# A change to a kernel

A Trainium2 kernel in raw Bass. Each change is traced through the code before it is run; then its result is given, and at the end why.

## The kernel

This version passes the check below. Parts that the changes do not touch are left out, as marked.

~~~python
from contextlib import ExitStack
import numpy as np
import concourse.bass as bass
from concourse import mybir
F32 = mybir.dt.float32
F32R = mybir.dt.float32r
I32 = mybir.dt.int32
ALU = mybir.AluOpType
ACT = mybir.ActivationFunctionType
AX = mybir.AxisListType
P = 128
N = 6250
D = 256
HALVES = D // P
E_GNN = 106250
LAYERS = 3
EPS = 1e-5
TILES = -(-N // P)
NPAD = TILES * P
TAIL = N - (TILES - 1) * P
BATCH = 7
BATCHES = TILES // BATCH
SPLIT = BATCHES - 2
ROUTED = ((0, SPLIT * BATCH), (SPLIT * BATCH, TILES))
PAIRS = (BATCH + 1) // 2
CHUNKS = 4
GE = CHUNKS * P
GROUPS = -(-E_GNN // GE)
HALF_GROUPS = 4
SLOTS = HALF_GROUPS * CHUNKS
LOOPS = GROUPS // (2 * HALF_GROUPS)
HID_AT, OUT_AT, TURN_AT, KEEP_AT, ROWS_AT = 1, 3, 5, 4, 6
GROWS = GROUPS // 2
LAST_E = E_GNN - (GROUPS - 1) * GE
NODES_B = 2 * P
LAG = 3
FRONT = LAG * NODES_B
BLOCKS = LOOPS + 2
COLS = FRONT + NPAD + P
ARENA = TILES * (D + 2)
EXPERTS = 8
FF = 1024
FC = FF // P
CAP = -(-5 * N // (4 * EXPERTS))
CT = -(-CAP // P)
CAPP = CT * P
HALF_T = -(-CT // 2)
LAST_M = -(-(CAP - (CT - 1) * P) // 32) * 32
HALF_COLS = (HALF_T * P, (CT - HALF_T - 1) * P + LAST_M)
FINISH_AT = (1, 4, 8)
W_AT = 1
RPAIRS = CT // 2
ROW = D + 2
NO_SLOT = EXPERTS * CAPP
NEG_INF = float("-inf")
SLOW_STEPS = 2 + TILES * 6
assert TILES % BATCH == 0 and GROUPS % (2 * HALF_GROUPS) == 0
assert FRONT + N == (BLOCKS - 1) * NODES_B + TAIL
assert 0 < LAST_E < GE and GROWS <= P and CT % 2 == 0 and RPAIRS <= 4 and HALF_T * P <= 512
def gnn_moe_program(nc, t, out):
    with ExitStack() as ctx:
        def sb(name, shape, dt=F32):
            return ctx.enter_context(nc.sbuf_tensor(name, shape, dt))
        def sem(name):
            return ctx.enter_context(nc.semaphore(name))
        h_dram = [nc.dram_tensor(f"h_dram{i}", (FRONT + NPAD, D), F32, kind="Internal").ap() for i in range(LAYERS)]
        dispatch_dram = nc.dram_tensor("dispatch_dram", (EXPERTS * CAPP, ROW), F32, kind="Internal").ap()
        x_dram = nc.dram_tensor("x_dram", (NPAD, D), F32, kind="Internal").ap()
# ... lines 69 to 74 left out
        arena = sb("arena", [P, ARENA])
        tokens = arena[:, 0:TILES * ROW].rearrange("p (t d) -> p t d", d=ROW)
        at = 0
        def carve(words):
            nonlocal at
            at += words
            assert at <= ARENA
            return arena[:, at - words:at]
# ... lines 83 to 85 left out
        def carve_prep(dt=F32):
            return carve(2 * GE).bitcast(dt).rearrange("p (q e) -> p q e", q=2)
# ... lines 88 to 115 left out
        PARAMS = 1 + LAYERS * 6 + 2
        CONSTS = 14
        NVEC = VEC0 + LAYERS * 4 * HALVES
        vec_rows = arena[0:NVEC, ARENA - P:]
        assert prep0 + COLS <= ARENA - P and at <= ARENA - P
        vecs = sb("vecs", [P, NVEC])
# ... lines 122 to 132 left out
        ln_w = sb("ln_w", [P, 10, BATCH])
        TE = TILES * EXPERTS
        tok_i = sb("tok_i", [P, TILES], I32)
        exp_i = sb("exp_i", [P, TE], I32)
        route = sb("route", [P, 12, TILES])
        queued = sb("queued", [P, EXPERTS])
        scatter_idx = sb("scatter_idx", [P, TILES], I32)
        numbers = sb("numbers", [P, 2, CT], I32)
        weights = sb("weights", [P, 2, CT])
        W = HALVES * FF
        HM = 2 * FC * HALF_T * P
        agg_flat = agg[:, :, :].rearrange("p m n -> p (m n)")
        w_exp = agg_flat[:, 0:4 * W].rearrange("p (w o n) -> p w o n", w=2, o=2)
        at_bufT, at_y = 4 * W, 4 * W + 2 * HALVES * CAPP
        def as_parts(name, shape, at_byte):
            return nc.alloc_sbuf_tensor_at(name, shape, F32R, offset=at_byte)
        w_parts = as_parts("w_parts", [P, 2, 2, W], at_agg)
        bufT_parts = as_parts("bufT_parts", [P, 2, HALVES, CAPP], at_agg + 4 * at_bufT)
        hmid_parts = [as_parts(f"hmid_parts{n}", [P, 2, FC, HALF_T * P], at) for n, at in enumerate((at_x, at_arena))]
        y_out = agg_flat[:, at_y:at_y + CT * D].rearrange("p (c d) -> p c d", c=CT)
        hmid = [flat[:, 0:HM].rearrange("p (o f n) -> p o f n", o=2, f=FC) for flat in (x_flat, arena)]
# ... lines 154 to 159 left out
        def pair_tiles(p):
            return range(2 * p, min(2 * p + 2, BATCH))
        def tok_slot(p, n):
            q = p % 3
            assert FRONT >= 6 * P
            at = agg[:, q, 0:4 * P].rearrange("p (c w) -> p c w", w=D) if q < 2 else agg[:, :, 4 * P:6 * P]
            return at[:, 0:n, :]
        def pair_before(i, p):
            return PAIRS * i + (PAIRS if p == 0 else PAIRS + 1 if p == 3 else p + 1)
        nm_flat = nm[:, :, :].rearrange("p a b -> p (a b)")
        fm_flat = fm[:, :, :, :].rearrange("p a m b -> p (a m b)")
        def route_place(part, k):
            lo, hi = ROUTED[part]
            n = (hi - lo) * EXPERTS
            if part == 0:
                assert 7 * EXPERTS <= P
                return agg[:, 0, FRONT + k * n:FRONT + (k + 1) * n]
            return (nm_flat, fm_flat)[k // 4][:, k % 4 * n:(k % 4 + 1) * n]
        bank = [ctx.enter_context(nc.psum_tensor(f"bank{i}", [P, 512], F32)) for i in range(8)]
# ... lines 179 to 197 left out
        X_TILES = (range(0, 4), range(4, BATCH))
# ... lines 199 to 229 left out
        routed = sem("routed")
# ... lines 231 to 235 left out
        w_lo = [sem(f"w_lo{w}") for w in range(2)]
        b2_in = [sem(f"b2_in{i}") for i in range(2)]
        buf_in = [sem(f"buf_in{i}") for i in range(2)]
        bufT_turned = sem("bufT_turned")
        bufT_hi = sem("bufT_hi")
        bufT_copied = sem("bufT_copied")
        numbered = sem("numbered")
        f_summed = sem("f_summed")
        f_read = sem("f_read")
        f_split = sem("f_split")
        y_summed = sem("y_summed")
        y_added = sem("y_added")
        y_weighted = sem("y_weighted")
        fix = sem("fix")
        y_done = sem("y_done")
        y_cleared = sem("y_cleared")
        x_saved = sem("x_saved")
        xrow_in = [sem(f"xrow_in{c}") for c in range(CT)]
        out_prefilled = sem("out_prefilled")
        result_out = [sem(f"result_out{c}") for c in range(CT)]
        def gate(eng, semaphore, value):
            eng.wait_ge(semaphore, value)
            eng.sem_inc(gate_passed, 1)
        def queue_no(i, s):
            return (i, 1) if s == 0 else (i + 1, 0)
        def wgt(layer, which, k, m):
            return w_gnn[:, layer, which, k, m * P:(m + 1) * P]
        def vec(layer, which, m):
            c = VEC0 + (layer * 4 + which) * HALVES + m
            return vecs[:, c:c + 1]
        def places(is_short):
            if is_short:
                return short[0], short[1], nm[:, 2:3, :], bank[0:3]
            return hid, u_stage, nm[:, 0:2, :], bank[4:7]
        def x_into_agg(eng, copy, which, i):
            for j in X_TILES[which]:
                gate(eng, x_turned, i * BATCH + j + 1)
                copy(agg[:, :, bass.ds(FRONT + (i * BATCH + j) * P, P)],
                     bank[j][:, 0:D].rearrange("p (m n) -> p m n", m=HALVES)).then_inc(x_in_agg[which], 1)
        block = ctx.enter_context(nc.Block())
        @block.sync
        def _(sp):
            sp.wait_ge(cleared, 2)
            for flat, dst in ((t["dst"], dst_i), (t["src"], src_i)):
                sp.dma_start(dst[0:GROWS, 0, :],
                             flat[0:GROWS * GE].rearrange("(p e) -> p e", e=GE)).then_inc(edges_in, 16)
                sp.dma_start(dst[0:GROWS - 1, 1, :],
                             flat[GROWS * GE:(GROUPS - 1) * GE].rearrange("(p e) -> p e", e=GE)).then_inc(edges_in, 16)
                sp.dma_start(dst[GROWS - 1:GROWS, 1, 0:LAST_E],
                             flat[(GROUPS - 1) * GE:E_GNN].rearrange("(p e) -> p e", p=1)).then_inc(edges_in, 16)
            sp.wait_ge(cleared, 3)
            for i in range(BATCHES):
# ... lines 288 to 294 left out
            with sp.Fori(0, BATCHES) as i:
                for j in range(BATCH):
                    sp.wait_ge(x_normed, i * BATCH + j + 1)
                    sp.dma_start(h_dram[0][bass.ds(FRONT + (i * BATCH + j) * P, P), :], nm[:, j, :]).then_inc(stored[j], 16)
            def store_block(layer, i):
                sp.wait_ge(u_read, layer * BLOCKS + i + 2)
                sp.dma_start(h_dram[layer + 1][bass.ds(i * NODES_B, NODES_B), :].rearrange("(c p) d -> p c d", p=P),
                             places(False)[2]).then_inc(stored[0], 16)
            for layer in range(LAYERS - 1):
# ... lines 304 to 311 left out
                sp.dma_start(h_dram[layer + 1][(BLOCKS - 1) * NODES_B:(BLOCKS - 1) * NODES_B + P, :],
                             places(True)[2].rearrange("p c d -> p (c d)")).then_inc(stored[1], 16)
            def keep_batch(i, whole):
                gate(sp, h_read, i * PAIRS + 2 * PAIRS)
                here = bass.ds(i * BATCH * P, BATCH * P)
                batch = x_sb[:, bass.ds(i * BATCH, BATCH), :]
                sp.dma_start(x_dram[here, :].rearrange("(t p) d -> p t d", p=P), batch).then_inc(x_saved, 16)
                if whole:
                    sp.dma_start(out[here, :].rearrange("(t p) d -> p t d", p=P), batch).then_inc(out_prefilled, 16)
                for j in range(BATCH):
                    sp.wait_ge(tok_normed, i * BATCH + j + 1)
                    sp.dma_start(tokens[:, bass.ds(i * BATCH + j, 1), 0:D], nm[:, j:j + 1, :]).then_inc(tok_kept[j], 16)
# ... lines 324 to 330 left out
            def load_weights(w, e):
                src = t["L0_ffn_w1" if w == 0 else "L0_ffn_w2"]
                src = src[bass.ds(e, 1)] if not isinstance(e, int) else src[e:e + 1]
                c = HALVES if w == 0 else FC
                sp.dma_start(w_exp[:, w, 1, :].rearrange("p (c n) -> p c n", c=c),
                             src.rearrange("o (c p) n -> (o p) c n", p=P)).then_inc(w_in[w], 16)
            def load_b2(e, s):
                src = t["L0_ffn_b2"][bass.ds(e, 1), :] if not isinstance(e, int) else t["L0_ffn_b2"][e:e + 1, :]
                sp.dma_start(b2_rows[:, s], src.rearrange("o d -> (o d)").partition_broadcast(P)).then_inc(b2_in[s], 16)
            def load_buf(e, s):
                sp.dma_start(buf[:, s], dispatch_dram[bass.ds(e * CAPP, CAPP), :].rearrange(
                    "(c p) d -> p c d", p=P)).then_inc(buf_in[s], 16)
# ... lines 343 to 373 left out
        def _(pool):
# ... lines 375 to 429 left out
            for part, (lo, hi) in enumerate(ROUTED):
                pool.wait_ge(routed, part + 1)
                for j in range(BATCH):
                    pool.wait_ge(tok_kept[j], 16 * (hi // BATCH + 1))
# ... lines 434 to 441 left out
            def serve(i, s):
                e = 2 * i + s
                gate(pool, numbered, 2 * (e + 1))
                for c in range(CT):
                    if not (isinstance(e, int) and e == 0):
                        gate(pool, result_out[c], 16 * e)
                    pool.indirect_dma_start(
                        xrows[:, c, :], None, x_dram,
                        bass.IndirectOffsetOnAxis(ap=numbers[:, s, c:c + 1], axis=0)).then_inc(xrow_in[c], 16)
                for c in range(CT):
                    if c % 2 == 0:
                        gate(pool, y_done, e * RPAIRS + c // 2 + 1)
                    pool.indirect_dma_start(
                        out, bass.IndirectOffsetOnAxis(ap=numbers[:, s, c:c + 1], axis=0), xrows[:, c, :], None,
                        bounds_check=N - 1, oob_is_err=False).then_inc(result_out[c], 16)
            serve(0, 0)
            serve(0, 1)
            with pool.Fori(1, EXPERTS // 2) as i:
                for s in range(2):
                    serve(i, s)
        @block.scalar
        def _(act):
# ... lines 464 to 479 left out
            act.sem_inc(f_read, 4)
            def layer_norm_batch(i, nth, source, slot_free, done):
                act.wait_ge(ln_var, nth * BATCHES + i + 1)
                nc.scalar.activation(ln_w[:, 6, :], ln_w[:, 5, :], ACT.Sqrt).then_inc(ln_std, 1)
                gate(act, ln_ready, nth * BATCHES + i + 1)
                for j in range(BATCH):
                    slot_free(j)
                    nc.scalar.activation(nm[:, j:j + 1, :], source[:, bass.ds(i * BATCH + j, 1), :], ACT.Identity,
                                         bias=ln_w[:, 8, j:j + 1], scale=ln_w[:, 7, j:j + 1]).then_inc(done, 1)
            layer_norm_batch(0, 0, x_sb, lambda j: None, x_normed)
            with act.Fori(1, BATCHES) as i:
                def slot_free(j):
                    gate(act, stored[j], 16 * i)
                    gate(act, x_turned, (i - 1) * BATCH + j + 1)
# ... lines 494 to 501 left out
                def mlp_hid(b, size, is_short=False):
                    to, _, _, banks = places(is_short)
                    if not is_short:
                        gate(act, out_summed, b + 1)
                    gate(act, hid_summed, b + 1)
                    for m in range(HALVES):
                        ins = nc.scalar.activation(to[:, m, 0:size], banks[0][:, m * NODES_B:m * NODES_B + size], ACT.Relu,
                                                   bias=vec(layer, 0, m))
                    ins.then_inc(hid_ready, 1)
                def mlp_u(b, size, is_short=False):
                    _, to, _, banks = places(is_short)
                    if not is_short:
                        gate(act, u_kept, b + 1)
                        if layer < LAYERS - 1:
                            gate(act, u_turned, b + 1)
                    gate(act, out_summed, b + 2)
                    for m in range(HALVES):
                        ins = nc.scalar.activation(to[:, m, 0:size], banks[1][:, m * NODES_B:m * NODES_B + size], ACT.Relu,
                                                   bias=vec(layer, 1, m))
                    ins.then_inc(u_ready, 1)
# ... lines 522 to 558 left out
            for j in range(BATCH):
                act.wait_ge(stored[j], 16 * (BATCHES + (LAYERS - 1) * (BLOCKS - 1 if j == 0 else 1 if j == 1 else 0)))
            def h_norm(i):
                for m in range(HALVES):
                    ins = nc.scalar.activation(fm[:, :, m, :],
                                               agg[:, m, bass.ds(FRONT + i * BATCH * P, BATCH * P)].rearrange("p (j n) -> p j n", n=P),
                                               ACT.Identity, bias=bn_w[:, 4, m:m + 1], scale=bn_w[:, 3, m:m + 1])
                ins.then_inc(h_normed, 1)
            def tok_norm(i):
                def slot_free(j):
                    gate(act, tok_turned, i * PAIRS + j // 2 + 1)
                    gate(act, tok_kept[j], i * 16 + 16)
                layer_norm_batch(i, 1, x_sb, slot_free, tok_normed)
            def exponentials(part):
                act.wait_ge(exp_in, part + 1)
                nc.scalar.activation(route_place(part, 2), route_place(part, 1), ACT.Exp).then_inc(exp_done, 1)
# ... lines 575 to 581 left out
            exponentials(1)
            def hi_weights(w, e):
                gate(act, w_in[w], 16 * (e + 1))
                nc.scalar.copy(w_parts[:, w, 0, :], w_exp[:, w, 1, :]).then_inc(w_hi[w], 1)
            def weigh(s, e, c):
                gate(act, y_added, e * CT + c + 1 + 2)
                nc.scalar.activation(y_out[:, c, :], y_out[:, c, :], ACT.Copy, scale=weights[:, s, c:c + 1]).then_inc(y_weighted, 1)
            def expert(i, s, last=False):
                e = 2 * i + s
                for q in range(2 * FC):
                    n, f = q // FC, q % FC
                    if q % FC == 0:
                        gate(act, y_summed, e * CT) if not (isinstance(e, int) and e == 0) else None
                    gate(act, f_summed, e * 2 * FC + q + 1)
                    cols = HALF_COLS[n]
                    bias = vecs[:, bass.ds(e * FC + f, 1)] if not isinstance(e, int) else vecs[:, e * FC + f:e * FC + f + 1]
                    nc.scalar.activation(hmid_parts[n][:, 0, f, 0:cols], bank[q % 4][:, 0:cols], ACT.Relu, bias=bias)
                    nc.scalar.activation(hmid[n][:, 1, f, 0:cols], bank[q % 4][:, 0:cols], ACT.Relu, bias=bias).then_inc(f_read, 1)
                    if q == FC - 1:
                        hi_weights(1, e)
                for c in range(CT):
                    weigh(s, e, c)
                    if c == W_AT and not last:
                        hi_weights(0, e + 1)
            hi_weights(0, 0)
            act.wait_ge(y_cleared, 1)
            with act.Fori(0, EXPERTS // 2 - 1) as i:
                for s in range(2):
                    expert(i, s)
            expert(EXPERTS // 2 - 1, 0)
            expert(EXPERTS // 2 - 1, 1, True)
        @block.tensor
        def _(pe):
# ... lines 615 to 631 left out
            pe.wait_ge(tables_ready, 2)
            def turn_tile(src, j, done):
                for m in range(HALVES):
                    ins = pe.transpose(bank[j][:, m * P:(m + 1) * P], src(m), ident[:, :])
                ins.then_inc(done, 1)
            with pe.Fori(0, BATCHES) as i:
                for j in range(BATCH):
                    which = 0 if j in X_TILES[0] else 1
                    pe.wait_ge(x_in_agg[which], i * len(X_TILES[which]) + X_TILES[which].index(j) + 1)
                    pe.sem_inc(gate_passed, 1)
                    pe.wait_ge(x_normed, i * BATCH + j + 1)
# ... lines 643 to 649 left out
            for layer in range(LAYERS):
                width = D + 1 if layer == 0 else D
                def turn_partial(par, done):
                    if layer == 0:
                        pe.transpose(bank[2 + par][0:1, D:D + P], partial[:, par, D:D + 1], ident[:, :])
                    for m in range(HALVES):
                        ins = pe.transpose(bank[2 + par][:, m * P:(m + 1) * P], partial[:, par, m * P:(m + 1) * P], ident[:, :])
                    ins.then_inc(done, 1)
                def turn_sums(g, par):
                    pe.wait_ge(partial_copied, g + 1 + 2)
                    pe.sem_inc(gate_passed, 1)
                    gate(pe, added, g + 1)
                    turn_partial(par, sums_turned)
# ... lines 663 to 676 left out
                def mlp_second(idx, size, is_short=False):
                    b = layer * BLOCKS + idx
                    from_hid, _, _, banks = places(is_short)
                    gate(pe, hid_ready, b + 2)
                    if not is_short:
                        gate(pe, u_ready, b + 1)
                    for m in range(HALVES):
                        for k in range(HALVES):
                            ins = pe.matmul(banks[1][:, m * NODES_B:m * NODES_B + size], wgt(layer, 1, k, m), from_hid[:, k, 0:size],
                                            start=(k == 0), stop=(k == HALVES - 1))
                    ins.then_inc(out_summed, 1)
                def mlp_turn(idx, size, is_short=False):
                    b = layer * BLOCKS + idx
                    _, from_u, _, banks = places(is_short)
                    if layer < LAYERS - 1:
                        gate(pe, u_ready, b + 2)
                        if not is_short:
                            gate(pe, u_read, b + 1)
                        for c in range(size // P):
                            for m in range(HALVES):
                                ins = pe.transpose(banks[2][:, c * D + m * P:c * D + (m + 1) * P],
                                                   from_u[:, m, c * P:(c + 1) * P], ident[:, :])
                        ins.then_inc(u_turned, 1)
# ... lines 700 to 751 left out
            pe.wait_ge(wa_scaled, LAYERS - 1)
            def turn_pair(p, to, src, done):
                for n, j in enumerate(pair_tiles(p)):
                    for m in range(HALVES):
                        ins = pe.transpose(to[:, n * D + m * P:n * D + (m + 1) * P], src(j, m), ident[:, :])
                ins.then_inc(done, 1)
            def h_turn(i):
                pe.wait_ge(h_normed, i + 1)
                pe.sem_inc(gate_passed, 1)
                for p in range(PAIRS):
                    gate(pe, h_read, i * PAIRS + p + 1)
                    turn_pair(p, bank[p], lambda j, m: fm[:, j, m, :], h_turned)
            def score(i, meanwhile=None):
                def scores(p):
                    pe.wait_ge(tok_copied, i * PAIRS + p + 1 + PAIRS)
                    pe.sem_inc(gate_passed, 1)
                    tiles = pair_tiles(p)
                    for n, j in enumerate(tiles):
                        for m in range(HALVES):
                            ins = pe.matmul(bank[7][:, bass.ds((i * BATCH + j) * EXPERTS, EXPERTS)],
                                            tok_slot(p, len(tiles))[:, n, m * P:(m + 1) * P], gate_w[:, m, :],
                                            start=(m == 0), stop=(m == HALVES - 1))
                    ins.then_inc(tok_scored, 1)
                def turn_tokens(p):
                    gate(pe, tok_normed, i * BATCH + pair_tiles(p)[-1] + 1)
                    gate(pe, tok_copied, pair_before(i, p))
                    turn_pair(p, bank[4 + p % 3], lambda j, m: nm[:, j, m * P:(m + 1) * P], tok_turned)
# ... lines 779 to 786 left out
            def count(part):
                pe.wait_ge(chosen, part + 1)
                lo, hi = ROUTED[part]
                n = (hi - lo) * EXPERTS
                pe.matmul(bank[4][:, 0:n], upto[:, :], route_place(part, 4), start=True, stop=True).then_inc(counted, 1)
                pe.matmul(bank[5][:, 0:n], ones[:, :], route_place(part, 4), start=True, stop=True).then_inc(counted, 1)
                pe.wait_ge(routed, part + 1)
            h_turn(0)
            h_turn(1)
# ... lines 796 to 800 left out
            count(1)
            def turn_buf(i, s, c):
                gate(pe, bufT_copied, (2 * i + s) * CT + c + 1)
                for k in range(HALVES):
                    ins = pe.transpose(bank[6 + c % 2][:, k * P:(k + 1) * P], buf[:, s, c, k * P:(k + 1) * P], ident[:, :])
                ins.then_inc(bufT_turned, 1)
            def expert(i, s, last=False):
                e = 2 * i + s
                gate(pe, w_lo[0], e + 1)
                for q in range(2 * FC):
                    n, f = q // FC, q % FC
                    cols = HALF_COLS[n]
                    if f == 0:
                        gate(pe, bufT_copied, e * CT + (CT if n else HALF_T) + 2)
                    gate(pe, f_read, e * 2 * FC + q + 1)
                    for k in range(HALVES):
                        for a, b in ((0, 0), (0, 1), (1, 0)):
                            ins = pe.matmul(bank[q % 4][:, 0:cols],
                                            w_parts[:, 0, a, k * FF + f * P:k * FF + (f + 1) * P],
                                            bufT_parts[:, b, k, n * HALF_T * P:n * HALF_T * P + cols],
                                            start=(k == 0 and a + b == 0), stop=(k == HALVES - 1 and a == 1))
                    ins.then_inc(f_summed, 1)
                gate(pe, w_lo[1], e + 1)
                if not last:
                    ni, ns = queue_no(i, s)
                    gate(pe, buf_in[ns], 16 * (ni + 1))
                for c in range(CT):
                    if not last:
                        turn_buf(ni, ns, c)
                    n, at = c // HALF_T, c % HALF_T * P
                    if at == 0:
                        gate(pe, f_split, e * 2 * FC + (n + 1) * FC)
                    m = LAST_M if c == CT - 1 else P
                    gate(pe, y_added, e * CT + c + 1)
                    for f in range(FC):
                        for a, b in ((0, 0), (0, 1), (1, 0)):
                            ins = pe.matmul(bank[4 + c % 2][0:m, 0:D], hmid_parts[n][:, a, f, at:at + m],
                                            w_parts[:, 1, b, f * D:(f + 1) * D],
                                            start=(f == 0 and a + b == 0), stop=(f == FC - 1 and a == 1))
                    ins.then_inc(y_summed, 1)
            pe.wait_ge(buf_in[0], 16)
            for c in range(CT):
                turn_buf(0, 0, c)
            with pe.Fori(0, EXPERTS // 2 - 1) as i:
                for s in range(2):
                    expert(i, s)
            expert(EXPERTS // 2 - 1, 0)
            expert(EXPERTS // 2 - 1, 1, True)
        @block.vector
        def _(dve):
            steps = 0
            def link(ins):
                nonlocal steps
                steps += 1
                ins.then_inc(prep, 1)
                dve.wait_ge(prep, steps)
            dve.sem_inc(added, 2)
            dve.sem_inc(u_kept, 1)
# ... lines 859 to 864 left out
            G = slice(0, GROWS)
# ... lines 866 to 895 left out
            LN_STEPS = BATCH + 6
            def ln_stats(nb, j, tile):
                dve.bn_stats(ln_st[:, j, :], tile).then_inc(ln_steps, 1)
            def ln_finish(nb):
# ... lines 900 to 902 left out
                gate(dve, ln_steps, s0 + BATCH)
                dve.tensor_tensor(w(0), col(1), col(4), ALU.add).then_inc(ln_steps, 1)
                dve.tensor_tensor(w(1), col(1), col(4), ALU.subtract).then_inc(ln_steps, 1)
                dve.tensor_tensor(w(2), col(2), col(5), ALU.add).then_inc(ln_steps, 1)
# ... lines 907 to 915 left out
            def x_scales(i):
                for j in range(BATCH):
                    ln_stats(i, j, x_sb[:, bass.ds(i * BATCH + j, 1), :].rearrange("p a d -> p (a d)"))
                ln_finish(i)
# ... lines 920 to 934 left out
            for layer in range(LAYERS):
                def add_window(first, par, done):
                    if layer == 0:
                        counts = deg_row[0:1, bass.ds(first, P)]
                        dve.tensor_tensor(counts, counts, bank[2 + par][0:1, D:D + P], ALU.add)
                    window = agg[:, :, bass.ds(first, P)]
                    dve.tensor_tensor(window, window, bank[2 + par][:, 0:D].rearrange("p (m n) -> p m n", m=HALVES),
                                      ALU.add).then_inc(done, 1)
                def one_hots(g, gl, par):
                    dve.wait_ge(summed, g - 2 + 1 + 4)
                    dve.tensor_tensor(onehot[:, par], iota[:, :].unsqueeze(1).to_broadcast([P, CHUNKS, P]),
                                      rel_cols[:, bass.ds(gl * CHUNKS, CHUNKS)].unsqueeze(2).to_broadcast([P, CHUNKS, P]),
                                      ALU.is_equal).then_inc(onehot_ready, 1)
                def add_sums(g, gl, par):
                    first = dve.value_load(base_row[0:1, bass.ds(gl, 1)], min_val=0, max_val=N - 1)
                    gate(dve, added, g + 2)
                    gate(dve, sums_turned, g + 1 + 2)
                    add_window(FRONT + first, par, added)
                def mlp_keep(idx, size, real, is_short=False):
                    b = layer * BLOCKS + idx
                    u = places(is_short)[1]
                    gate(dve, u_ready, b + 2)
                    for m in range(HALVES):
                        dve.bn_stats(bn_st[:, m, bass.ds(idx, 1), :].rearrange("p a s -> p (a s)"), u[:, m, 0:real])
                    dve.tensor_copy(agg[:, :, bass.ds(idx * NODES_B, size)], u[:, :, 0:size]).then_inc(u_kept, 1)
                def mlp_rows(idx, size, is_short=False):
                    b = layer * BLOCKS + idx
                    _, _, to, banks = places(is_short)
                    if layer < LAYERS - 1:
                        if is_short:
                            gate(dve, stored[1], 16 * (BATCHES + layer))
                        else:
                            gate(dve, stored[0], 16 * (BATCHES + layer * (BLOCKS - 1) + idx))
                        gate(dve, u_turned, b + 2)
                        dve.tensor_copy(to.rearrange("p c d -> p (c d)"), banks[2][:, 0:size // P * D]).then_inc(u_read, 1)
# ... lines 970 to 1025 left out
                link(dve.tensor_tensor(bn_w[:, 5, :], bn_mv[:, :, 0], bn_w[:, 3, :], ALU.mult))
                dve.tensor_tensor(bn_w[:, 4, :], beta, bn_w[:, 5, :], ALU.subtract).then_inc(bn_ready, 1)
            def add_h(i):
                for p in range(PAIRS):
                    n = len(pair_tiles(p))
                    x_pair = x_sb[:, bass.ds(i * BATCH + 2 * p, n), :].rearrange("p a d -> p (a d)")
                    gate(dve, h_turned, i * PAIRS + p + 1)
                    dve.tensor_tensor(x_pair, x_pair, bank[p][:, 0:n * D], ALU.add).then_inc(h_read, 1)
                for j in range(BATCH):
                    gate(dve, h_read, i * PAIRS + j // 2 + 1 + PAIRS)
                    ln_stats(i + BATCHES, j, x_sb[:, bass.ds(i * BATCH + j, 1), :].rearrange("p a d -> p (a d)"))
                ln_finish(i + BATCHES)
            def copy_tokens(i):
                for p in range(PAIRS):
                    n = len(pair_tiles(p))
                    gate(dve, tok_turned, i * PAIRS + p + 1 + PAIRS)
                    gate(dve, tok_scored, pair_before(i, p))
                    dve.tensor_copy(tok_slot(p, n), bank[4 + p % 3][:, 0:n * D].rearrange("p (c w) -> p c w", w=D)).then_inc(tok_copied, 1)
            def by_tile(flat):
                return flat.rearrange("p (t e) -> p t e", e=EXPERTS)
            SHIFTED_MAX, SUM, INV, PROB, CHOICE_8, CHOICE, REAL, PLACE, KEPT, SENT, ROW_S, ROW_T = range(12)
            def route_part(part):
# ... lines 1048 to 1050 left out
                def row(r):
                    return route[:, r, lo:hi]
                def wide(r):
                    return row(r).unsqueeze(2).to_broadcast([P, hi - lo, EXPERTS])
# ... lines 1055 to 1060 left out
                link(dve.tensor_reduce(row(SHIFTED_MAX), by_tile(r_a), AX.X, ALU.max))
                dve.tensor_tensor(by_tile(r_b), by_tile(r_a), wide(SHIFTED_MAX), ALU.subtract).then_inc(exp_in, 1)
                dve.wait_ge(exp_done, part + 1)
                link(dve.tensor_reduce(row(SUM), by_tile(r_c), AX.X, ALU.add))
# ... lines 1065 to 1078 left out
                for e in range(EXPERTS):
                    dve.tensor_tensor_scan(r_a[:, e:n:EXPERTS], ones[:, 0:hi - lo], r_f[:, e:n:EXPERTS], 0.0, ALU.mult, ALU.add).then_inc(scanned, 1)
                dve.wait_ge(scanned, (part + 1) * EXPERTS)
                if part == 0:
                    link(dve.tensor_copy(queued[:, :], r_a[:, n - EXPERTS:n]))
                else:
                    link(dve.tensor_tensor(by_tile(r_a), by_tile(r_a), queued[:, :].unsqueeze(1).to_broadcast([P, hi - lo, EXPERTS]), ALU.add))
                link(dve.tensor_tensor(r_a, r_a, r_f, ALU.subtract))
                link(dve.tensor_tensor(r_a, r_a, bank[4][:, 0:n], ALU.add))
                link(dve.tensor_tensor(r_a, r_a, r_e, ALU.mult))
                link(dve.tensor_reduce(row(PLACE), by_tile(r_a), AX.X, ALU.add))
                link(dve.tensor_scalar(row(KEPT), row(PLACE), float(CAP), None, ALU.is_le))
                link(dve.tensor_tensor(row(SENT), row(KEPT), row(REAL), ALU.mult))
# ... lines 1092 to 1094 left out
                link(dve.tensor_copy(tokens[:, lo:hi, D:D + 1].bitcast(I32), tok_i[:, lo:hi].unsqueeze(2)))
                dve.tensor_copy(tokens[:, lo:hi, D + 1:D + 2], row(PROB).unsqueeze(2)).then_inc(routed, 1)
            add_h(0)
            with dve.Fori(1, SPLIT + 1) as i:
# ... lines 1099 to 1104 left out
            route_part(1)
            def lo_weights(w, e):
                gate(dve, w_hi[w], e + 1)
                dve.tensor_tensor(w_parts[:, w, 1, :], w_exp[:, w, 1, :], w_parts[:, w, 0, :].bitcast(F32), ALU.subtract).then_inc(w_lo[w], 1)
            def split_buf(i, s, c):
                t_no = (2 * i + s) * CT + c + 1
                turned_tile = bank[6 + c % 2][:, 0:D].rearrange("p (k n) -> p k n", k=HALVES)
                hi, lo = (bufT_parts[:, o, :, c * P:(c + 1) * P] for o in range(2))
                gate(dve, bufT_turned, t_no)
                dve.tensor_copy(hi, turned_tile).then_inc(bufT_hi, 1)
                gate(dve, bufT_hi, t_no)
                dve.tensor_tensor(lo, turned_tile, hi.bitcast(F32), ALU.subtract).then_inc(bufT_copied, 1)
            def finish_pair(i, s, r):
                e = 2 * i + s
                y2 = y_out[:, 2 * r:2 * r + 2, :].rearrange("p c d -> p (c d)")
                x2 = xrows[:, 2 * r:2 * r + 2, :].rearrange("p c d -> p (c d)")
                step = (e * RPAIRS + r) * 3
                gate(dve, y_weighted, e * CT + 2 * r + 2)
                if isinstance(e, int) and step == 0:
                    pass
                else:
                    gate(dve, y_done, e * RPAIRS + r)
                dve.tensor_scalar(finite, y2, 0.0, 0.0, ALU.mult, ALU.is_equal)
                dve.tensor_scalar(safe, y2, 1e4, -1e4, ALU.min, ALU.max).then_inc(fix, 1)
                gate(dve, fix, step + 1)
                dve.scalar_tensor_tensor(out=safe, in0=y2, scalar=NEG_INF, in1=safe, op0=ALU.is_ge, op1=ALU.mult).then_inc(fix, 1)
                gate(dve, fix, step + 2)
                dve.copy_predicated(safe, finite, y2).then_inc(fix, 1)
                gate(dve, fix, step + 3)
                for c in (2 * r, 2 * r + 1):
                    gate(dve, xrow_in[c], 16 * (e + 1))
                dve.tensor_tensor(x2, x2, safe, ALU.add).then_inc(y_done, 1)
            def expert(i, s, first=False, last=False):
                e = 2 * i + s
                pi, ps = (i, 0) if s == 1 else (i - 1, 1)
                ni, ns = queue_no(i, s)
                for q in range(2 * FC):
                    n, f = q // FC, q % FC
                    cols = HALF_COLS[n]
                    gate(dve, f_read, e * 2 * FC + q + 1 + 4)
                    whole = hmid[n][:, 1, f, 0:cols]
                    dve.tensor_tensor(hmid_parts[n][:, 1, f, 0:cols], whole, hmid_parts[n][:, 0, f, 0:cols].bitcast(F32), ALU.subtract).then_inc(f_split, 1)
                    if q == FC - 1:
                        lo_weights(1, e)
                    if not first and q in FINISH_AT[:RPAIRS - 1]:
                        finish_pair(pi, ps, FINISH_AT.index(q) + 1)
                gate(dve, b2_in[s], 16 * (i + 1))
                for c in range(CT):
                    if not last:
                        if c == 0:
                            take_numbers(ni, ns)
                        split_buf(ni, ns, c)
                    gate(dve, y_summed, e * CT + c + 1)
                    if not first and c % 2 == 0:
                        gate(dve, y_done, (e - 1) * RPAIRS + c // 2 + 1)
                    m = LAST_M if c == CT - 1 else P
                    dve.tensor_tensor(y_out[0:m, c, :], bank[4 + c % 2][0:m, 0:D], b2_rows[0:m, s], ALU.add).then_inc(y_added, 1)
                    if c == W_AT + 1 and not last:
                        lo_weights(0, e + 1)
                    if last and c % 2 == 1 and c > 1:
                        finish_pair(i, s, c // 2 - 1)
                if not last:
                    finish_pair(i, s, 0)
            def take_numbers(i, s):
                e = 2 * i + s
                gate(dve, buf_in[s], 16 * (i + 1))
                if not (isinstance(e, int) and e < 2):
                    for c in range(CT):
                        gate(dve, result_out[c], 16 * (e - 1))
                dve.tensor_copy(numbers[:, s, :], buf[:, s, :, D:D + 1].bitcast(I32).rearrange("p c o -> p (c o)")).then_inc(numbered, 1)
                dve.tensor_copy(weights[:, s, :], buf[:, s, :, D + 1:D + 2].rearrange("p c o -> p (c o)")).then_inc(numbered, 1)
            lo_weights(0, 0)
# ... lines 1177 to 1181 left out
            expert(0, 1)
            with dve.Fori(1, EXPERTS // 2 - 1) as i:
                for s in range(2):
                    expert(i, s)
            expert(EXPERTS // 2 - 1, 0)
            expert(EXPERTS // 2 - 1, 1, last=True)
            finish_pair(EXPERTS // 2 - 1, 1, RPAIRS - 1)
_INS = ["x", "src", "dst"] + [f"L0_gnn_{n}" for l in (1, 2, 3) for n in
                              (f"W{l}a", f"b{l}a", f"W{l}b", f"b{l}b", f"g{l}", f"be{l}")] + \
       [f"L0_ffn_{n}" for n in ("gate_w", "gate_b", "w1", "b1", "w2", "b2")]
def kernel(**inputs):
    import numpy as _np
    import concourse.bacc as _bacc
# ... lines 1195 to 1198 left out
    for name in _INS:
        a = _np.ascontiguousarray(inputs[name])
        arrays[f"in_{name}_dram"] = a
        args[name] = nc.dram_tensor(f"in_{name}_dram", a.shape, _mybir.dt.from_np(a.dtype), kind="ExternalInput").ap()
    out = nc.dram_tensor("out_dram", (N, D), _mybir.dt.float32, kind="ExternalOutput").ap()
# ... lines 1204 to 1207 left out
~~~

## The check

Each version is built for the chip and then run in the instruction-level simulator with its race detector on. The run must end, and the outputs must be finite and agree with the reference within bounds. A version can fail by a data race, a semaphore race, a deadlock, NaN or inf, wrong values, a read of memory that it has not written, or a refusal by the build. The simulator fills memory that was never written with NaN and refuses most reads of bytes that still belong to an earlier tile.

## Change 1, to the kernel above

~~~diff
--- before.py
+++ after.py
@@ -47,7 +47,7 @@
 HALF_T = -(-CT // 2)
 LAST_M = -(-(CAP - (CT - 1) * P) // 32) * 32
 HALF_COLS = (HALF_T * P, (CT - HALF_T - 1) * P + LAST_M)
-FINISH_AT = (1, 4, 8)
+FINISH_AT = (1, 4)
 W_AT = 1
 RPAIRS = CT // 2
 ROW = D + 2
@@ -56,7 +56,7 @@
 SLOW_STEPS = 2 + TILES * 6
 assert TILES % BATCH == 0 and GROUPS % (2 * HALF_GROUPS) == 0
 assert FRONT + N == (BLOCKS - 1) * NODES_B + TAIL
-assert 0 < LAST_E < GE and GROWS <= P and CT % 2 == 0 and RPAIRS <= 4 and HALF_T * P <= 512
+assert 0 < LAST_E < GE and GROWS <= P and CT % 4 == 0 and HALF_T * P <= 512
 def gnn_moe_program(nc, t, out):
     with ExitStack() as ctx:
         def sb(name, shape, dt=F32):
@@ -136,6 +136,8 @@
         exp_i = sb("exp_i", [P, TE], I32)
         route = sb("route", [P, 12, TILES])
         queued = sb("queued", [P, EXPERTS])
+        second_f = sb("second_f", [1, EXPERTS])
+        second = sb("second", [1, EXPERTS], I32)
         scatter_idx = sb("scatter_idx", [P, TILES], I32)
         numbers = sb("numbers", [P, 2, CT], I32)
         weights = sb("weights", [P, 2, CT])
@@ -256,6 +258,13 @@
         def gate(eng, semaphore, value):
             eng.wait_ge(semaphore, value)
             eng.sem_inc(gate_passed, 1)
+        def has_second(eng, e):
+            return eng.value_load(second[0:1, e:e + 1] if isinstance(e, int) else second[0:1, bass.ds(e, 1)],
+                                  min_val=0, max_val=1)
+        def skip(eng, semaphore, done, steps):
+            eng.wait_ge(semaphore, done)
+            eng.sem_inc(semaphore, steps)
+        H2 = CT - HALF_T
         def queue_no(i, s):
             return (i, 1) if s == 0 else (i + 1, 0)
         def wgt(layer, which, k, m):
@@ -588,21 +597,35 @@
                 nc.scalar.activation(y_out[:, c, :], y_out[:, c, :], ACT.Copy, scale=weights[:, s, c:c + 1]).then_inc(y_weighted, 1)
             def expert(i, s, last=False):
                 e = 2 * i + s
-                for q in range(2 * FC):
-                    n, f = q // FC, q % FC
-                    if q % FC == 0:
-                        gate(act, y_summed, e * CT) if not (isinstance(e, int) and e == 0) else None
-                    gate(act, f_summed, e * 2 * FC + q + 1)
+                def hidden(n):
+                    if not (isinstance(e, int) and e == 0):
+                        gate(act, y_summed, e * CT)
                     cols = HALF_COLS[n]
-                    bias = vecs[:, bass.ds(e * FC + f, 1)] if not isinstance(e, int) else vecs[:, e * FC + f:e * FC + f + 1]
-                    nc.scalar.activation(hmid_parts[n][:, 0, f, 0:cols], bank[q % 4][:, 0:cols], ACT.Relu, bias=bias)
-                    nc.scalar.activation(hmid[n][:, 1, f, 0:cols], bank[q % 4][:, 0:cols], ACT.Relu, bias=bias).then_inc(f_read, 1)
-                    if q == FC - 1:
-                        hi_weights(1, e)
-                for c in range(CT):
+                    for f in range(FC):
+                        q = n * FC + f
+                        gate(act, f_summed, e * 2 * FC + q + 1)
+                        bias = vecs[:, bass.ds(e * FC + f, 1)] if not isinstance(e, int) else vecs[:, e * FC + f:e * FC + f + 1]
+                        nc.scalar.activation(hmid_parts[n][:, 0, f, 0:cols], bank[q % 4][:, 0:cols], ACT.Relu, bias=bias)
+                        nc.scalar.activation(hmid[n][:, 1, f, 0:cols], bank[q % 4][:, 0:cols], ACT.Relu, bias=bias).then_inc(f_read, 1)
+                more = has_second(act, e)
+                hidden(0)
+                hi_weights(1, e)
+                with act.If(more > 0):
+                    hidden(1)
+                with act.Else():
+                    skip(act, f_read, e * 2 * FC + FC + 4, FC)
+                act.end_ifs()
+                for c in range(HALF_T):
                     weigh(s, e, c)
                     if c == W_AT and not last:
                         hi_weights(0, e + 1)
+                with act.If(more > 0):
+                    for c in range(HALF_T, CT):
+                        weigh(s, e, c)
+                with act.Else():
+                    skip(act, y_weighted, e * CT + HALF_T, H2)
+                act.end_ifs()
+            act.wait_ge(routed, 2)
             hi_weights(0, 0)
             act.wait_ge(y_cleared, 1)
             with act.Fori(0, EXPERTS // 2 - 1) as i:
@@ -806,27 +829,20 @@
                 ins.then_inc(bufT_turned, 1)
             def expert(i, s, last=False):
                 e = 2 * i + s
-                gate(pe, w_lo[0], e + 1)
-                for q in range(2 * FC):
-                    n, f = q // FC, q % FC
+                def first_layer(n):
                     cols = HALF_COLS[n]
-                    if f == 0:
-                        gate(pe, bufT_copied, e * CT + (CT if n else HALF_T) + 2)
-                    gate(pe, f_read, e * 2 * FC + q + 1)
-                    for k in range(HALVES):
-                        for a, b in ((0, 0), (0, 1), (1, 0)):
-                            ins = pe.matmul(bank[q % 4][:, 0:cols],
-                                            w_parts[:, 0, a, k * FF + f * P:k * FF + (f + 1) * P],
-                                            bufT_parts[:, b, k, n * HALF_T * P:n * HALF_T * P + cols],
-                                            start=(k == 0 and a + b == 0), stop=(k == HALVES - 1 and a == 1))
-                    ins.then_inc(f_summed, 1)
-                gate(pe, w_lo[1], e + 1)
-                if not last:
-                    ni, ns = queue_no(i, s)
-                    gate(pe, buf_in[ns], 16 * (ni + 1))
-                for c in range(CT):
-                    if not last:
-                        turn_buf(ni, ns, c)
+                    gate(pe, bufT_copied, e * CT + (CT if n else HALF_T) + 2)
+                    for f in range(FC):
+                        q = n * FC + f
+                        gate(pe, f_read, e * 2 * FC + q + 1)
+                        for k in range(HALVES):
+                            for a, b in ((0, 0), (0, 1), (1, 0)):
+                                ins = pe.matmul(bank[q % 4][:, 0:cols],
+                                                w_parts[:, 0, a, k * FF + f * P:k * FF + (f + 1) * P],
+                                                bufT_parts[:, b, k, n * HALF_T * P:n * HALF_T * P + cols],
+                                                start=(k == 0 and a + b == 0), stop=(k == HALVES - 1 and a == 1))
+                        ins.then_inc(f_summed, 1)
+                def second_layer(c):
                     n, at = c // HALF_T, c % HALF_T * P
                     if at == 0:
                         gate(pe, f_split, e * 2 * FC + (n + 1) * FC)
@@ -838,6 +854,34 @@
                                             w_parts[:, 1, b, f * D:(f + 1) * D],
                                             start=(f == 0 and a + b == 0), stop=(f == FC - 1 and a == 1))
                     ins.then_inc(y_summed, 1)
+                gate(pe, w_lo[0], e + 1)
+                more = has_second(pe, e)
+                first_layer(0)
+                with pe.If(more > 0):
+                    first_layer(1)
+                with pe.Else():
+                    gate(pe, bufT_copied, (e + 1) * CT + 2)
+                    skip(pe, f_summed, e * 2 * FC + FC, FC)
+                pe.end_ifs()
+                gate(pe, w_lo[1], e + 1)
+                if not last:
+                    ni, ns = queue_no(i, s)
+                    gate(pe, buf_in[ns], 16 * (ni + 1))
+                for c in range(HALF_T):
+                    if not last:
+                        turn_buf(ni, ns, c)
+                    second_layer(c)
+                with pe.If(more > 0):
+                    for c in range(HALF_T, CT):
+                        if not last:
+                            turn_buf(ni, ns, c)
+                        second_layer(c)
+                with pe.Else():
+                    if not last:
+                        for c in range(HALF_T, CT):
+                            turn_buf(ni, ns, c)
+                    skip(pe, y_summed, e * CT + HALF_T, H2)
+                pe.end_ifs()
             pe.wait_ge(buf_in[0], 16)
             for c in range(CT):
                 turn_buf(0, 0, c)
@@ -1082,6 +1126,9 @@
                 if part == 0:
                     link(dve.tensor_copy(queued[:, :], r_a[:, n - EXPERTS:n]))
                 else:
+                    link(dve.tensor_tensor(second_f[:, :], r_a[0:1, n - EXPERTS:n], queued[0:1, :], ALU.add))
+                    link(dve.tensor_scalar(second_f[:, :], second_f[:, :], float(HALF_T * P), None, ALU.is_gt))
+                    link(dve.tensor_copy(second[:, :], second_f[:, :]))
                     link(dve.tensor_tensor(by_tile(r_a), by_tile(r_a), queued[:, :].unsqueeze(1).to_broadcast([P, hi - lo, EXPERTS]), ALU.add))
                 link(dve.tensor_tensor(r_a, r_a, r_f, ALU.subtract))
                 link(dve.tensor_tensor(r_a, r_a, bank[4][:, 0:n], ALU.add))
@@ -1134,36 +1181,73 @@
                 for c in (2 * r, 2 * r + 1):
                     gate(dve, xrow_in[c], 16 * (e + 1))
                 dve.tensor_tensor(x2, x2, safe, ALU.add).then_inc(y_done, 1)
+            def finish_second(i, s, more):
+                e = 2 * i + s
+                with dve.If(more > 0):
+                    for r in range(HALF_T // 2, RPAIRS):
+                        finish_pair(i, s, r)
+                with dve.Else():
+                    skip(dve, fix, 3 * (e * RPAIRS + HALF_T // 2), 3 * (H2 // 2))
+                    skip(dve, y_done, e * RPAIRS + HALF_T // 2, H2 // 2)
+                dve.end_ifs()
             def expert(i, s, first=False, last=False):
                 e = 2 * i + s
                 pi, ps = (i, 0) if s == 1 else (i - 1, 1)
                 ni, ns = queue_no(i, s)
-                for q in range(2 * FC):
-                    n, f = q // FC, q % FC
+                def split_hidden(n, f):
                     cols = HALF_COLS[n]
-                    gate(dve, f_read, e * 2 * FC + q + 1 + 4)
-                    whole = hmid[n][:, 1, f, 0:cols]
-                    dve.tensor_tensor(hmid_parts[n][:, 1, f, 0:cols], whole, hmid_parts[n][:, 0, f, 0:cols].bitcast(F32), ALU.subtract).then_inc(f_split, 1)
-                    if q == FC - 1:
-                        lo_weights(1, e)
-                    if not first and q in FINISH_AT[:RPAIRS - 1]:
-                        finish_pair(pi, ps, FINISH_AT.index(q) + 1)
-                gate(dve, b2_in[s], 16 * (i + 1))
-                for c in range(CT):
-                    if not last:
-                        if c == 0:
-                            take_numbers(ni, ns)
-                        split_buf(ni, ns, c)
+                    gate(dve, f_read, e * 2 * FC + n * FC + f + 1 + 4)
+                    dve.tensor_tensor(hmid_parts[n][:, 1, f, 0:cols], hmid[n][:, 1, f, 0:cols],
+                                      hmid_parts[n][:, 0, f, 0:cols].bitcast(F32), ALU.subtract).then_inc(f_split, 1)
+                def add_bias(c):
                     gate(dve, y_summed, e * CT + c + 1)
                     if not first and c % 2 == 0:
                         gate(dve, y_done, (e - 1) * RPAIRS + c // 2 + 1)
                     m = LAST_M if c == CT - 1 else P
                     dve.tensor_tensor(y_out[0:m, c, :], bank[4 + c % 2][0:m, 0:D], b2_rows[0:m, s], ALU.add).then_inc(y_added, 1)
+                if not first:
+                    more_before = has_second(dve, 2 * pi + ps)
+                for f in range(FC):
+                    split_hidden(0, f)
+                    if f == FINISH_AT[0] and not first:
+                        for r in range(1, HALF_T // 2):
+                            finish_pair(pi, ps, r)
+                    if f == FINISH_AT[1] and not first:
+                        finish_second(pi, ps, more_before)
+                lo_weights(1, e)
+                more = has_second(dve, e)
+                with dve.If(more > 0):
+                    for f in range(FC):
+                        split_hidden(1, f)
+                with dve.Else():
+                    skip(dve, f_split, e * 2 * FC + FC, FC)
+                dve.end_ifs()
+                gate(dve, b2_in[s], 16 * (i + 1))
+                if not last:
+                    take_numbers(ni, ns)
+                for c in range(HALF_T):
+                    if not last:
+                        split_buf(ni, ns, c)
+                    add_bias(c)
                     if c == W_AT + 1 and not last:
                         lo_weights(0, e + 1)
-                    if last and c % 2 == 1 and c > 1:
-                        finish_pair(i, s, c // 2 - 1)
-                if not last:
+                if last:
+                    for r in range(HALF_T // 2):
+                        finish_pair(i, s, r)
+                with dve.If(more > 0):
+                    for c in range(HALF_T, CT):
+                        if not last:
+                            split_buf(ni, ns, c)
+                        add_bias(c)
+                with dve.Else():
+                    if not last:
+                        for c in range(HALF_T, CT):
+                            split_buf(ni, ns, c)
+                    skip(dve, y_added, e * CT + HALF_T + 2, H2)
+                dve.end_ifs()
+                if last:
+                    finish_second(i, s, more)
+                else:
                     finish_pair(i, s, 0)
             def take_numbers(i, s):
                 e = 2 * i + s
@@ -1185,7 +1269,6 @@
                     expert(i, s)
             expert(EXPERTS // 2 - 1, 0)
             expert(EXPERTS // 2 - 1, 1, last=True)
-            finish_pair(EXPERTS // 2 - 1, 1, RPAIRS - 1)
 _INS = ["x", "src", "dst"] + [f"L0_gnn_{n}" for l in (1, 2, 3) for n in
                               (f"W{l}a", f"b{l}a", f"W{l}b", f"b{l}b", f"g{l}", f"be{l}")] + \
        [f"L0_ffn_{n}" for n in ("gate_w", "gate_b", "w1", "b1", "w2", "b2")]
~~~

### Trace

1. Hunks in order.
 - `FINISH_AT` becomes `(1, 4)`; the assert becomes `CT % 4 == 0`.
 - New SBUF tensors `second_f` [1, 8] fp32 and `second` [1, 8] int32.
 - New helpers `has_second` (value_load), `skip` (wait, then sem_inc), and `H2`.
 - Scalar: `hidden(n)`; an If around `hidden(1)` and around weigh c=4..7; skips on `f_read` and `y_weighted`; new `act.wait_ge(routed, 2)`.
 - Tensor: `first_layer`, `second_layer`; Ifs with skips on `f_summed` and `y_summed`; `turn_buf` kept in both arms.
 - Vector, `route_part`: three linked ops that write `second`.
 - Vector, expert: `finish_second`, `split_hidden`, `add_bias`; skips on `fix`, `y_done`, `f_split`, `y_added`; the trailing `finish_pair` is removed.
 - Pool `serve` is not touched.

2. Constants. CAP = ceil(31250/32) = 977, CT = 8, HALF_T = 4, H2 = 4, RPAIRS = 4, LAST_M = 96, HALF_COLS = (512, 480), FC = 8. The new assert holds: 8 % 4 = 0 and 512 <= 512. The added space is 32 bytes of data per tensor; the total cannot be formed, and the growth is small.

3. Is `second` written before each read? `link(dve.tensor_copy(second...))` waits for its own completion, and the later `.then_inc(routed, 1)` of part 1 follows it on the vector queue. Scalar reads after `act.wait_ge(routed, 2)`. Tensor reads after `count(1)`, which ends with `pe.wait_ge(routed, part + 1)` = 2. Vector reads after its own link. The operands are fp32 SBUF, both starting at partition 0. All three readers are covered.

4. Is the threshold right? `r_a[0:1, n - EXPERTS:n]` is the inclusive scan's last tile for part 1, and `queued` is part 0's. Their sum is the count of the expert, provided `r_f` holds tile totals; the line that fills `r_f` is left out. A count over 512 means a slot in tile 4 or later. With 512 or fewer, no real row lies in tiles 4..7. If padding rows are included they can only raise the count, which is conservative.

5. First-layer counts, skip path, e=0. `f_read` starts at 4; eight reads give 12. `skip(act, f_read, 0+8+4, 8)` gives 20. Tensor for e=1, q=0 needs 17, so it waits for the skip, and banks 0..3 have been read by then. `f_summed`: 8, skip to 16; scalar for e=1 needs 17. `f_split`: 8, skip to 16; tensor for e=1 needs 24. For e=7, `f_summed` goes 120 to 128 by either arm. Each of these semaphores has one incrementing engine, and the skip waits for the earlier increments first. No wait can be met by the wrong one.

6. Second-layer counts. `y_summed`: e*8+4, then +4. `y_added`, whose offset of 2 is set in a left-out line: the skip waits e*8+6 and adds 4. At e=3 that is 30 to 34, and tensor for e=4, c=0 needs 33, c=1 needs 34. `y_weighted`: 28 to 32 at e=3. These agree with the full arm.

7. `fix` and `y_done`. Order per expert: r=0 at its own end, r=1 at f=1 of the next, then `finish_second` at f=4. At e=0 the first two pairs leave `fix` = 6 and `y_done` = 2. `skip(dve, fix, 6, 6)` gives 12 and `skip(dve, y_done, 2, 2)` gives 4. The next expert's r=0 has step 12 and wants `y_done` 4. For e=7, r=0,1 run before the If and `finish_second` after it, ending at `y_done` 32. The removed trailing call is replaced.

8. Could the turns deadlock? In the full arm tensor does turn c, matmul c, and vector does `split_buf` c, `add_bias` c. In the skip arm tensor turns 4..7 and vector splits 4..7. Tensor reads `bufT_parts` only in first layers, which precede all turns on its queue. `take_numbers` for e+1 waits `result_out[c]` >= 16*e, the scatters of e-1; these need `y_done` 4*e, reached at f=4 of e. No cycle.

9. Weight buffers: `hi_weights(0, e + 1)` follows weigh c=1, which needs `y_added`, hence tensor's second layer, hence all first-layer reads. `hi_weights(1, e)` follows `gate(act, y_summed, e * CT)`, and the skip adds only after tile 3's matmul is done. Ordered.

10. Which waits disappear in the vector skip arm? `finish_pair` for r=2,3 contained `gate(dve, xrow_in[c], 16 * (e + 1))` for c=4..7 and then `.then_inc(y_done, 1)`. `skip` raises `y_done` without any wait on `xrow_in`. Who else waits for `xrow_in`? Pool's `serve` is printed whole: it issues the gather into `xrows[:, c, :]` with `.then_inc(xrow_in[c], 16)`, then for even c gates only `y_done`, and issues the scatter that reads `xrows[:, c, :]`. It never waits `xrow_in`.

11. Is the gather of c=4 ordered before its scatter by another chain? For e=0 on the skip arm: pool issues gathers 0..7. Vector waits `xrow_in[0..3]` in r=0,1 and skips to `y_done` = 4. Pool passes `y_done` >= 3 and issues the scatter of `xrows[:, 4, :]`. `xrow_in[4]` has been observed by nobody; `xrow_in[0..3]` belong to other DMAs. Both DMAs are on Pool's queue, but the Trainium skill (DMA: Bandwidth & Descriptors) states that two DMAs on the same engine and queue are not ordered, and that a DMA reading what an earlier one wrote must wait on its semaphore. The passing code agrees: the opposite direction, scatter then next gather, has `gate(pool, result_out[c], 16 * e)`. So the gather's write and the scatter's read of `xrows[:, 4:8, :]` are unordered.

12. Does the content matter? The rows are empty slots whose indices are presumably past N-1, so `bounds_check=N - 1, oob_is_err=False` drops the writes and values would stay right. The source operand is still `xrows[:, c, :]`. Whether a detector counts a read whose every row is dropped is not shown. In time the gather is likely long finished, but an unordered pair does not become ordered by that.

13. Is the skip arm taken? It needs an expert with 512 or fewer tokens against a mean of 781. The inputs are not printed. The change gains only when this happens, which makes it likely but not certain. If every expert exceeds 512, all the Ifs take the full arm and step 10 never arises.

14. `value_load` with a dynamic index on vector matches the use of `base_row`. Its use on scalar and tensor, and If/Else/end_ifs, rest on builder behaviour that is not shown; nothing printed contradicts it.

15. Weighing. Counts, weights, buffers and `second` close. The only fault found is the lost `xrow_in` wait: on any skipped expert, Pool's scatter of tiles 4..7 reads `xrows` with nothing ordering it after the gather. It depends on the data, not on the schedule. The forecast is a data race, with a pass if no expert is short.

Verdict before the run: it fails with a data race (chance of passing: 36 in 100).

### Result

The version failed with a data race.

~~~text
RaceCondition: Single-core race (core 0)
READ(arena) without proper synchronization with prior op WRITE(arena) that updates xrow_in4 to 64, but this READ only waited on xrow_in4 >= 48. Both are SDMA packets (numbered per (queue, engine) ring, over the whole run, in the order their producers registered them): prior is packets on SWDGE queue 0 (qPoolDynamic) engines 0,1,2,3,4,5,6,7,8,9,10,11,12,13,14,15 (#2597 on engine 0); current is packets on SWDGE queue 0 (qPoolDynamic) engines 0,1,2,3,4,5,6,7,8,9,10,11,12,13,14,15 (#2605 on engine 0): same ring (engine 0), but no packet from #2597 up to (not including) #2605 carries DMB, and a bit [cut]
Prior Instruction I-1446 :  PL DMACopy out=[dt.float32@arena_set+9216:[[12642, 128], [1, 256]]] in=[dt.float32@x_dram_set:[[256, 6272], [1, 256]], dt.int32@numbers_set+12:[[16, 128], [1, 1]], R[Pool_last_index_1444]] queue=qPoolDynamic mode=Copy oob_is_err=True cce_op=AluOpType.bypass single_packet=False ant_dge_precooked=False  update:S[xrow_in4]+=16
Current Instruction I-1490 :  PL DMACopy out=[dt.float32@out_dram_set:[[256, 6250], [1, 256]]] in=[dt.float32@arena_set+9216:[[12642, 128], [1, 256]], dt.int32@numbers_set+12:[[16, 128], [1, 1]], R[Pool_val_6249_1488]] queue=qPoolDynamic mode=Copy oob_is_err=False cce_op=AluOpType.bypass single_packet=False ant_dge_precooked=False  update:S[result_out4]+=16
~~~

## Trying a fix

Steps 10 and 11 found this fault. The write I-1446 raises `xrow_in4` to 64, expert 3's gather; the read I-1490 is its scatter, covered only to 48. The skip arm of `finish_second` must wait for `xrow_in[4..7]` before it raises `y_done`. The message's end is cut.

~~~diff
--- before.py
+++ after.py
@@ -1188,4 +1188,6 @@
                         finish_pair(i, s, r)
                 with dve.Else():
+                    for c in range(HALF_T, CT):
+                        gate(dve, xrow_in[c], 16 * (e + 1))
                     skip(dve, fix, 3 * (e * RPAIRS + HALF_T // 2), 3 * (H2 // 2))
                     skip(dve, y_done, e * RPAIRS + HALF_T // 2, H2 // 2)
~~~

Both arms now wait for all four gathers before the `y_done` increments that release Pool, so each scatter follows its gather. The counts of `fix` and `y_done` stay the same. No cycle appears: expert e's gathers need only the scatters of e-1, released earlier. The remaining risk is a later fault hidden by this one, in the left-out lines or a skip arm after expert 3, and it is moderate. Chance of passing: 83 in 100.

The patched version passed the check.

The pass confirms that the Else arm's waits close the race and that no later fault shows; the patched version was not run on a chip. This is a cure. In the skip arm Vector waits for gathers whose data it does not use; Pool could instead wait for each gather before its scatter. The forecast's "all four gathers" fits the skip arm; the full arm waits for two per increment. "need only the scatters of e-1" omits `numbered`.

## Why change 1 failed

The rule comes from the Trainium skill's DMA page: a DMA that reads what an earlier DMA wrote must wait on that DMA's semaphore, since a shared queue does not order a read after an earlier write. Before the change, `finish_pair` made that wait ahead of each `y_done` increment and so carried it to Pool.

The missing order is real on a chip; harm to the output is unclear, as the dropped writes likely hide it.

The trace in hindsight. The verdict of a data race was right. Recounted against the code, the totals in steps 5 to 8 that decide the case hold, among them `y_added` 30 to 34 at e=3 and `y_done` 4 after a skip at e=0. The result settles step 12's doubt: the checker counts the scatter's source read even with `oob_is_err=False`. It also settles step 13's: a short expert occurs, expert 3, where the trace used e=0 as its example. Step 14's reading of If and `value_load` on three engines is borne out by the patched version's pass. Step 4 rested on the left-out line that fills `r_f`, and step 12 on index filling that is not printed.

To carry over. When a branch replaces skipped work by a bare semaphore increment, list the waits inside the skipped work. Check whether another engine that still issues its DMAs relied on that semaphore to know an earlier DMA had landed.
